# A change to a kernel

A Trainium2 kernel in Tile. Each change is traced through the code before it is run; then its result is given, and at the end why.

## The inputs

From the reference program:

~~~python
kernel_name = 'mk_conv_seq_d4_conv_nchw512_0ebaa5'
~~~

The reference program's inputs, by name, type and shape:

~~~text
x: float32 [8, 512, 32, 32]
L0_conv_gn_scale: float32 [512]
L0_conv_gn_bias: float32 [512]
L0_conv_qkv_w: float32 [1536, 512]
L0_conv_qkv_b: float32 [1536]
L0_conv_proj_w: float32 [512, 512]
L0_conv_proj_b: float32 [512]
L0_conv_inl_w: float32 [512, 512]
L0_conv_inl_b: float32 [512]
L1_conv_Wq: float32 [64, 512]
L1_conv_bq: float32 [64]
L1_conv_Wk: float32 [64, 512]
L1_conv_bk: float32 [64]
L1_conv_Wv: float32 [512, 512]
L1_conv_bv: float32 [512]
L2_conv_bias: float32 [512]
L2_conv_up_filter: float32 [12]
L2_conv_down_filter: float32 [12]
L3_conv_router_w: float32 [8, 512]
L3_conv_router_b: float32 [8]
L3_conv_w1: float32 [8, 128, 512, 1, 1]
L3_conv_w2: float32 [8, 128, 128, 3, 3]
L3_conv_w3: float32 [8, 512, 128, 1, 1]
L3_conv_g1: float32 [128]
L3_conv_b1: float32 [128]
L3_conv_m1: float32 [128]
L3_conv_v1: float32 [128]
L3_conv_g2: float32 [128]
L3_conv_b2: float32 [128]
L3_conv_m2: float32 [128]
L3_conv_v2: float32 [128]
L3_conv_g3: float32 [512]
L3_conv_b3: float32 [512]
L3_conv_m3: float32 [512]
L3_conv_v3: float32 [512]
~~~

## The kernel

This version passes the check below. Parts that the changes do not touch are left out, as marked.

~~~python
from contextlib import ExitStack, nullcontext
import concourse.bass as bass
import concourse.tile as tile
from concourse import mybir
from concourse.bass import ts
from concourse.masks import make_identity
from concourse._compat import with_exitstack
F32 = mybir.dt.float32
BF16 = mybir.dt.bfloat16
AF = mybir.ActivationFunctionType
ALU = mybir.AluOpType
AX = mybir.AxisListType
PSUM = bass.MemoryType.PSUM
DRAM = bass.MemoryType.DRAM
P = 128
B, C, H, W = 8, 512, 32, 32
S = H * W
CC = C // P
SC = S // P
HALF = 512
NH = 8
HD = C // NH
NE = 8
NTAP = 12
SQRT2 = 2.0 ** 0.5
UP, DN = 2 * W, W
QR = C // 2
WX = 2 * C + 9 * P
WU = 2 * C + 12 * P
PARTS = ("A11", "A12", "-A22", "S1", "S2", "S3", "S4")
BOUND = 1e20
def tile_conv_sequence(tc: tile.TileContext, a: dict, out: bass.AP):
    redo = tile_sequence(tc, a, out, False)
    with tc.If(redo > 0):
        tile_sequence(tc, a, out, True)
@with_exitstack
def tile_sequence(ctx: ExitStack, tc: tile.TileContext, a: dict, out: bass.AP, shifted: bool):
    nc = tc.nc
    run = "s" if shifted else "u"
    const = ctx.enter_context(tc.tile_pool(name=f"const_{run}", bufs=1))
    big = ctx.enter_context(tc.tile_pool(name=f"big_{run}", bufs=7))
    work = ctx.enter_context(tc.tile_pool(name=f"work_{run}", bufs=2))
    small = ctx.enter_context(tc.tile_pool(name=f"small_{run}", bufs=4))
    spill = ctx.enter_context(tc.tile_pool(name=f"spill_{run}", bufs=1, space=DRAM))
    ps_sc = ctx.enter_context(tc.tile_pool(name=f"ps_sc_{run}", bufs=2, space=PSUM))
    ps_tp = ctx.enter_context(tc.tile_pool(name=f"ps_tp_{run}", bufs=2, space=PSUM))
    ps_mm = ctx.enter_context(tc.tile_pool(name=f"ps_mm_{run}", bufs=2, space=PSUM))
    def big_tile(name, shape):
        return big.tile(shape, F32, tag="big", name=name)
    def bank(pool=None, name="mm"):
        pool = pool or ps_mm
        return pool.tile([P, HALF], F32, tag="bank", name=name)
    def tmp(name, n=HALF):
        if n == HALF:
            return work.tile([P, n], F32, tag="half", name=name, bufs=2)
        return work.tile([P, n], F32, tag="tmp", name=name, bufs=6)
    def sums(name):
        return work.tile([P, S], F32, tag="sums", name=name, bufs=2)
    def load_x(b):
        t = big_tile(f"x_{b}", [P, CC, S])
        for cc in range(CC):
            nc.sync.dma_start(t[:, cc, :], a["x"][b, ts(cc, P), :])
        return t
    x_next = load_x(0)
    ident = const.tile([P, P], F32, name="ident")
    make_identity(nc, ident)
    group_mean = const.tile([P, P], F32, name="group_mean")
# ... lines 68 to 70 left out
    eps = const.tile([P, 1], F32, name="eps")
    nc.vector.memset(eps, 1e-5)
    def load_const(key, pool=const):
        t = pool.tile(list(a[key].shape), F32, name=key, bufs=1)
        nc.gpsimd.dma_start(t, a[key])
        return t
    gn_scale, gn_bias = load_const("gn_scale"), load_const("gn_bias")
    qkv_b, inl_b, proj_b = load_const("qkv_b"), load_const("inl_b"), load_const("proj_b")
    ones = const.tile([P, P], F32, name="ones")
    nc.vector.memset(ones, 1.0)
    seen = const.tile([P, HALF], F32, name="seen")
    nc.vector.memset(seen, 0.0)
    NG = 2 * CC
    seen_sums = const.tile([P, B, 2 * NG], F32, name="seen_sums")
    nc.vector.memset(seen_sums, 0.0)
    v_row = const.tile([P, C], F32, name="v_row")
    qk1_b = const.tile([P, 1], F32, name="qk1_b")
    nc.gpsimd.dma_start(qk1_b[0:HD, :], a["bq"])
    nc.gpsimd.dma_start(qk1_b[HD:P, :], a["bk"])
    row_bias = const.tile([P, C], F32, name="row_bias")
    bias2 = tmp("bias2")
    up_h = const.tile([P, UP], F32, name="up_h")
    up_v = const.tile([P, UP], F32, name="up_v")
    dn_v = const.tile([P, DN], F32, name="dn_v")
    dn_h = const.tile([P, DN], F32, name="dn_h")
    def layer2_constants():
# ... lines 97 to 99 left out
        def scratch(name, n):
            used[0] += n
            assert used[0] <= S, used
            return setup[:, used[0] - n : used[0]]
        def count(name, pattern, base, per_partition):
            n = 1
            for _, k in pattern:
                n *= k
            t = scratch(name, n)
            nc.gpsimd.iota(
                t, pattern, base=base, channel_multiplier=per_partition,
                allow_small_or_imprecise_dtypes=True,
            )
            return t
# ... lines 114 to 123 left out
        def placed(name, idx, taps):
            n = idx.shape[1]
            t = scratch(f"placed_{name}", n)
            at = apart[:, 0 : n * NTAP].rearrange("p (n k) -> p n k", k=NTAP)
            wide = [t.unsqueeze(1).to_broadcast([P, n, NTAP]) for t in (tap, taps)]
            nc.vector.tensor_tensor(
                at, idx.unsqueeze(2).to_broadcast([P, n, NTAP]), wide[0], ALU.is_equal
            )
            nc.vector.tensor_tensor(at, at, wide[1], ALU.mult)
            nc.vector.tensor_reduce(t, at, AX.X, ALU.add)
            return t
        def turned(name, op, t):
            rows, n = op.shape[1], t.shape[1]
            wide = scratch(f"wide_{name}", P)
            nc.vector.tensor_copy(
                wide.rearrange("p (r k) -> p r k", k=n),
                t.unsqueeze(1).to_broadcast([P, P // n, n]),
            )
            ps = bank(ps_tp, f"turned_{name}")
            nc.tensor.transpose(ps[:, 0:rows], wide[0:rows, :], ident[0:rows, 0:rows])
            nc.vector.tensor_copy(op, ps[:, 0:rows])
        yield
        t = placed("up_h", at_up_h, taps_up)
        yield
        turned("up_h", up_h, t)
        yield
        t = placed("up_v", at_up_v, taps_up)
        yield
        turned("up_v", up_v, t)
        yield
        t = placed("dn_h", at_dn_h, taps_dn)
        yield
        turned("dn_h", dn_h, t)
        yield
        nc.vector.tensor_scalar_mul(dn_v, placed("dn_v", at_dn_v, taps_dn), SQRT2)
        yield
    across = [
        spill.tile([UP * H, QR], F32, name=f"across_{run}_{e}", tag=f"across_{e}") for e in range(2)
    ]
    back = [
        spill.tile([UP * H, QR], F32, name=f"back_{run}_{e}", tag=f"back_{e}") for e in range(2)
    ]
    def late_loads():
        nc.sync.dma_start(v_row, a["v_b"].partition_broadcast(P))
        nc.sync.dma_start(row_bias, a["bv"].partition_broadcast(P))
        nc.sync.dma_start(bias2, a["bias"].partition_broadcast(P))
    pooled = const.tile([P, CC, B], F32, name="pooled")
    router_w = const.tile([P, CC, NE], F32, name="router_w")
    router_b = const.tile([P, NE], F32, name="router_b")
    rw = const.tile([P, B, NE], F32, name="rw")
    mixed = [spill.tile([P, WX], F32, name=f"mixed_{run}_{b}", tag=f"mixed_{b}") for b in range(B)]
    def router_sums(b):
        parts = small.tile([P, CC, NE], F32, tag="parts", bufs=1, name=f"parts_{b}")
        nc.vector.tensor_tensor(
            parts, router_w, pooled[:, :, b].unsqueeze(2).to_broadcast([P, CC, NE]), ALU.mult
        )
        nc.vector.tensor_add(parts[:, 0:2, :], parts[:, 0:2, :], parts[:, 2:4, :])
        nc.vector.tensor_add(parts[:, 0, :], parts[:, 0, :], parts[:, 1, :])
        return parts[:, 0, :]
    def route(b, parts):
        ps = bank(ps_tp, f"router_{b}")
        nc.tensor.matmul(ps[:, 0:NE], ones, parts, start=True, stop=True)
        nc.vector.scalar_tensor_tensor(
            rw[:, b, :], ps[:, 0:NE], 1.0 / S, router_b, ALU.mult, ALU.add
        )
    def routed(b):
        nc.scalar.activation(rw[:, b, :], rw[:, b, :], AF.Sigmoid)
    def premix(b, halves=False):
        half, slots = NE // 2, 2
        read = big_tile(f"experts_{b}", [P, 2, NE, QR])
        pieces = [(at, min(QR, WX - at)) for at in range(0, WX, QR)]
        views, made = {}, {}
        def load(i):
            at, n = pieces[i]
            views[i] = [read[:, i % slots, ts(h, half), 0:n] for h in range(2)]
            nc.sync.dma_start(read[:, i % slots, :, 0:n], a["experts"][:, :, at : at + n])
        for i in range(slots):
            load(i)
        yield
        for i, (at, n) in enumerate(pieces):
            lo, hi = views.pop(i)
            def scaled(e):
                for h, t in enumerate((lo, hi)):
                    which = e + half * h
                    nc.scalar.activation(
                        t[:, e, :], t[:, e, :], AF.Copy, scale=rw[:, b, which : which + 1]
                    )
            def added(dst, x, y):
                nc.gpsimd.tensor_add(dst, x, y)
            if i % 2 == 0:
                acc = tmp(f"mix_{b}_{i}", S if halves else HALF)
            dst = acc[:, (i % 2) * QR : (i % 2) * QR + n]
            scaled(0)
            scaled(1)
            if halves:
                yield
            added(lo[:, 0:2, :], lo[:, 0:2, :], hi[:, 0:2, :])
            scaled(2)
            added(lo[:, 2, :], lo[:, 2, :], hi[:, 2, :])
            added(lo[:, 0, :], lo[:, 0, :], lo[:, 2, :])
            scaled(3)
            added(lo[:, 3, :], lo[:, 3, :], hi[:, 3, :])
            added(lo[:, 1, :], lo[:, 1, :], lo[:, 3, :])
            added(dst, lo[:, 0, :], lo[:, 1, :])
            if i % 2 == 1 or i == len(pieces) - 1:
                first = at + n - (i % 2 * QR + n)
                nc.gpsimd.dma_start(mixed[b][:, first : at + n], acc[:, 0 : at + n - first])
            if i + slots < len(pieces):
                load(i + slots)
            yield
    spilled = [spill.tile([C, S], F32, name=f"spill_{run}_{b}", tag=f"spill_{b}") for b in range(B)]
    def row_shifts(name, q, k, dst):
        neg_max = small.tile([P, SC], F32, tag="neg_max", name=f"neg_max_{name}")
        for ic in range(SC):
            ps = ps_sc.tile([P, S], F32, tag="scores", name=f"rows_{name}_{ic}")
            for h in range(2):
                nc.tensor.matmul(
                    ps[:, ts(h, HALF)], q[h][:, ts(ic, P)], k[h], start=True, stop=True
                )
            nc.vector.tensor_reduce(neg_max[:, ic : ic + 1], ps, AX.X, ALU.max, negate=True)
        ps = ps_sc.tile([P, S], F32, tag="scores", name=f"shift_{name}")
        for ic in range(SC):
            nc.tensor.transpose(ps[0:1, ts(ic, P)], neg_max[:, ic : ic + 1], ident)
        for d in dst:
            nc.vector.tensor_copy(d, ps[0:1, :])
    def scores_T(ps, k, q, shift):
        for r in range(2):
            nc.tensor.matmul(ps[r], k[r], q[r], start=True, stop=(shift is None))
        if shift is not None:
            for r in range(2):
                nc.tensor.matmul(
                    ps[r], ones[HD * r : HD * r + 1, :], shift[r], start=False, stop=True
                )
    def channel_stats(b, x):
        stats = sums(f"stats_{b}")[:, 0 : CC * 2 * 6].rearrange(
            "p (c h s) -> p c h s", c=CC, h=2
        )
        mv = small.tile([P, CC, 2], F32, tag="mv", bufs=2, name=f"mv_{b}")
        for cc in range(CC):
            for h in range(2):
                nc.vector.bn_stats(stats[:, cc, h, :], x[:, cc, ts(h, HALF)])
            nc.vector.bn_aggr(mv[:, cc, :], stats[:, cc, :, :].rearrange("p h s -> p (h s)"))
        return mv
    def norm_factors(b, mv, made):
        mean_c, var_c = mv[:, :, 0], mv[:, :, 1]
        ps = bank(ps_tp, f"gn_mean_{b}")
        nc.tensor.matmul(ps[:, 0:CC], group_mean, mean_c, start=True, stop=True)
        mean = small.tile([P, CC], F32, tag="gmean", bufs=2, name=f"gmean_{b}")
        nc.vector.tensor_copy(mean, ps[:, 0:CC])
        dev = small.tile([P, CC], F32, tag="gdev", bufs=2, name=f"gdev_{b}")
        nc.vector.tensor_sub(dev, mean_c, mean)
        nc.vector.tensor_mul(dev, dev, dev)
        nc.vector.tensor_add(dev, dev, var_c)
        yield
        ps = bank(ps_tp, f"gn_var_{b}")
        nc.tensor.matmul(ps[:, 0:CC], group_mean, dev, start=True, stop=True)
        mul = small.tile([P, CC], F32, tag="gmul", bufs=2, name=f"gmul_{b}")
        nc.scalar.activation(mul, ps[:, 0:CC], AF.Sqrt, bias=eps)
        nc.vector.reciprocal(mul, mul)
        nc.vector.tensor_mul(mul, mul, gn_scale)
        add = small.tile([P, CC], F32, tag="gadd", bufs=2, name=f"gadd_{b}")
        nc.vector.tensor_mul(add, mean, mul)
        nc.vector.tensor_sub(add, gn_bias, add)
        made.extend((mul, add))
        yield
    def group_norm(x, mul, add, eng):
        for cc in range(CC):
            at, by = x[:, cc, :], (mul[:, cc : cc + 1], add[:, cc : cc + 1])
            if eng is nc.vector:
                eng.tensor_scalar(at, at, *by, ALU.mult, ALU.add)
            else:
                eng.activation(at, at, AF.Identity, scale=by[0], bias=by[1])
    def project(ps, w, col, src, sh):
        for cc in range(CC):
            nc.tensor.matmul(
                ps, w[:, cc, col : col + P], src[:, cc, ts(sh, HALF)],
                start=(cc == 0), stop=(cc == CC - 1),
            )
    stored = {
        key: spill.tile([P, len(PARTS), 2, QR], F32, name=f"stored_{run}_{key}", tag=f"w_{key}")
        for key in ("q", "k", "v", "inl", "proj", "v1")
    }
    def weight(key, b):
        if not b:
            return weight_sums(key, *weight_quarters(key, tmp(f"raw_{key}", S)))
        t = wpool.tile([P, len(PARTS), 2, QR], F32, tag="w", name=f"w_{key}_{b}", bufs=3)
        nc.sync.dma_start(t, stored[key])
        return t
    def weight_quarters(key, raw):
        t = wpool.tile([P, len(PARTS), 2, QR], F32, tag="w", name=f"w_{key}_0", bufs=3)
        src = a["qkv_wT"][:, "qkv".index(key) * C :] if key in "qkv" else a[key + "_wT"]
        raw = raw.rearrange("p (a cc o) -> p a cc o", a=2, o=QR)
        a21, a22 = raw[:, 0], raw[:, 1]
        for dst, i, j in ((t[:, 0], 0, 0), (t[:, 1], 0, 1), (a21, 1, 0), (a22, 1, 1)):
            nc.sync.dma_start(
                dst, src[j * QR : j * QR + QR, i * QR : i * QR + QR].rearrange(
                    "(cc p) o -> p cc o", p=P
                )
            )
        return t, a21, a22
    def weight_sums(key, t, a21, a22, held=None):
        if held is not None:
            for i in (3, 5, 2):
                nc.gpsimd.tensor_copy(t[:, i, 0, 0:1], held)
        nc.gpsimd.tensor_add(t[:, 3], a21, a22)
        nc.gpsimd.tensor_sub(t[:, 4], t[:, 3], t[:, 0])
        nc.gpsimd.tensor_sub(t[:, 5], t[:, 0], a21)
        nc.gpsimd.tensor_sub(t[:, 6], t[:, 1], t[:, 4])
        nc.gpsimd.tensor_scalar(t[:, 2], a22, -1.0, None, ALU.mult)
        nc.gpsimd.dma_start(stored[key], t)
        return t
    def first_sums(t, a21, a22, held):
        nc.vector.tensor_copy(t[:, 3, 0, 0:1], held)
        nc.vector.tensor_add(t[:, 3], a21, a22)
        nc.vector.tensor_sub(t[:, 4], t[:, 3], t[:, 0])
    def first_rest(t, a21, a22):
        nc.vector.tensor_copy(t[:, 5, 0, 0:1], t[:, 4, 0, 0:1])
        nc.vector.tensor_sub(t[:, 5], t[:, 0], a21)
        nc.scalar.mul(t[:, 2], a22, -1.0)
        nc.vector.tensor_sub(t[:, 6], t[:, 1], t[:, 4])
        nc.gpsimd.dma_start(stored["q"], t)
        return t
    def sum_tiles(name):
        made = big_tile(f"T_{name}", [P, 8, HALF])
        at = ((0, 1), (7, 2), (6, 3), (5, 4))
        return [[made[:, i, :] for i in pair] for pair in at]
    def quarter_sum(t, src, cc, which):
        b11, b12 = src[:, cc, 0:HALF], src[:, cc, HALF:S]
        b21, b22 = src[:, cc + 2, 0:HALF], src[:, cc + 2, HALF:S]
        operands = ((b12, b11), (b22, t[0][cc]), (b22, b12), (t[1][cc], b21))
        for i in which:
            nc.vector.tensor_sub(t[i][cc], *operands[i])
    def quarter_sums(name, src):
        t = sum_tiles(name)
        for cc in range(2):
            quarter_sum(t, src, cc, range(4))
        return t
    def product(name, wt, src, sums_of, made, rows=False, within=None):
        banks = {"A": [bank(name=f"{name}_A{u}") for u in range(2)]}
        for key in "XY":
            two = ps_sc.tile([P, S], F32, tag="scores", name=f"{name}_{key}")
            banks[key] = [two[:, ts(u, HALF)] for u in range(2)]
        b11, b21, b22 = src[:, 0:2, 0:HALF], src[:, 2:4, 0:HALF], src[:, 2:4, HALF:S]
        order = (
            ("P1", "A", "A11", b11), ("C11", "A", "A12", b21), ("U2", "X", "S2", 1),
            ("U3", "X", "S3", 2), ("C22", "Y", "S1", 0), ("C21", "X", "-A22", 3),
            ("C12", "Y", "S4", b22),
        )
        for what, key, part, data in order:
# ... lines 373 to 375 left out
            else:
                data = [data[:, cc] for cc in range(2)]
            opens = what in ("P1", "U2", "C22")
            steps = [(u, s, cc) for u in range(2) for s in range(2 if rows else 1) for cc in range(2)]
            if within is not None and what == "U2":
                steps.sort(key=lambda step: step[2])
            for u, s, cc in steps:
# ... lines 383 to 394 left out
            for u in range(2):
                made(what, u, banks[key][u])
            yield
    def all_of(gen):
        for _ in gen:
            pass
    def pair_tmp(name):
        t = tmp(name, S)
        return [t[:, ts(u, HALF)] for u in range(2)]
    def channels(name, dst, bias):
        keep = {}
        def made(what, u, ps):
            lo, hi = bias[:, u : u + 1], bias[:, u + 2 : u + 3]
            first, second = slice(0, HALF), slice(HALF, S)
            if what in ("P1", "U2", "U3") and u == 0:
                keep[what] = pair_tmp(f"{name}_{what}")
            if what == "P1":
                nc.scalar.copy(keep["P1"][u], ps)
            elif what == "C11":
                nc.scalar.activation(dst[:, u, first], ps, AF.Identity, bias=lo)
            elif what in ("U2", "U3"):
                nc.vector.tensor_add(keep[what][u], ps, keep["P1"][u])
            else:
                at, add, term = {
                    "C22": (dst[:, u + 2, second], hi, "U3"),
                    "C21": (dst[:, u + 2, first], hi, "P1"),
                    "C12": (dst[:, u, second], lo, "U2"),
                }[what]
                nc.vector.scalar_tensor_tensor(at, ps, add, keep[term][u], ALU.add, ALU.add)
        return made
    def positions(name, dst, row=None):
        keep = {}
        def made(what, u, ps):
            def at(half, cols):
                return dst[:, 4 * half + 2 * u : 4 * half + 2 * u + 2, ts(cols, QR)]
            def two(t):
                return t.rearrange("p (s o) -> p s o", o=QR)
            def wide(cols):
                return row[:, ts(cols, QR)].unsqueeze(1).to_broadcast([P, 2, QR])
            ps = two(ps)
            if what in ("P1", "U2", "U3") and u == 0:
                keep[what] = pair_tmp(f"{name}_{what}")
                if what == "P1" and row is not None:
# ... lines 438 to 440 left out
            if what == "P1":
                if row is None:
                    nc.scalar.copy(first, ps)
                else:
                    nc.vector.tensor_add(first, ps, wide(0))
                    nc.vector.tensor_add(second, ps, wide(1))
            elif what == "C11":
                if row is None:
                    nc.scalar.copy(at(0, 0), ps)
                else:
                    nc.vector.tensor_add(at(0, 0), ps, wide(0))
            elif what in ("U2", "U3"):
                nc.vector.tensor_add(two(keep[what][u]), ps, first if what == "U2" else second)
            else:
                to, term = {
                    "C22": (at(1, 1), two(keep["U3"][u])),
                    "C21": (at(0, 1), second),
                    "C12": (at(1, 0), two(keep["U2"][u])),
                }[what]
                nc.vector.tensor_add(to, ps, term)
        return made
    def inner_step(name, hf):
        keep = {}
        def step(t, c, half):
            dst = hf[:, c, ts(half, HALF)]
            nc.vector.scalar_tensor_tensor(dst, t, 0.1, dst, ALU.mult, ALU.add)
        def tanh(t, ps, c):
            nc.scalar.activation(t, ps, AF.Tanh, bias=inl_b[:, c : c + 1])
        def made(what, u, ps):
            if what in ("P1", "C11", "U2", "U3") and u == 0:
                keep[what] = pair_tmp(f"{name}_{what}")
            if what == "P1":
                nc.scalar.copy(keep["P1"][u], ps)
            elif what == "C11":
                tanh(keep["C11"][u], ps, u)
                step(keep["C11"][u], u, 0)
            elif what in ("U2", "U3"):
                nc.vector.tensor_add(keep[what][u], ps, keep["P1"][u])
            else:
                term, c = {"C22": ("U3", u + 2), "C21": ("P1", u + 2), "C12": ("U2", u)}[what]
                t = keep[term][u]
                nc.vector.tensor_add(t, ps, t)
                tanh(t, t, c)
                if what == "C21":
                    step(t, c, 0)
                elif what == "C12":
                    step(t, c, 1)
                    step(keep["U3"][u], u + 2, 1)
        return made
    def residual(name, x):
        keep = {}
        def made(what, u, ps):
            x11, x12 = x[:, u, 0:HALF], x[:, u, HALF:S]
            x21, x22 = x[:, u + 2, 0:HALF], x[:, u + 2, HALF:S]
            lo, hi = proj_b[:, u : u + 1], proj_b[:, u + 2 : u + 3]
            if what == "P1":
                if u == 0:
                    keep["P1"] = pair_tmp(f"{name}_P1")
                nc.scalar.copy(keep["P1"][u], ps)
                return
            dst, add = {
                "C11": (x11, lo), "U2": (x12, lo), "U3": (x22, hi), "C21": (x21, hi),
                "C22": (x22, None), "C12": (x12, None),
            }[what]
            if add is None:
                nc.vector.tensor_add(dst, ps, dst)
            else:
                nc.vector.scalar_tensor_tensor(dst, ps, add, dst, ALU.add, ALU.add)
            t = keep["P1"][u]
            if what == "U2":
                nc.vector.tensor_add(x12, x12, t)
            elif what == "U3":
                lower = x[:, u + 2, :].rearrange("p (h n) -> p h n", h=2)
                nc.vector.tensor_add(
                    lower, lower, t.unsqueeze(1).to_broadcast([P, 2, HALF])
                )
        return made
    def queries(b, h, t, w):
        q = big_tile(f"q_{b}", [P, CC, S])
        return q, product(f"q_{b}", w["q"], h, t, channels(f"q_{b}", q, qkv_b[:, 0:CC]))
    def keys(b, h, t, w):
        k = big_tile(f"k_{b}", [P, CC, S])
        return k, product(
            f"k_{b}", w["k"], h, t, channels(f"k_{b}", k, qkv_b[:, CC : 2 * CC])
        )
    def values(b, h, t, w):
        v = big_tile(f"v_{b}", [P, SC, C])
        return v, product(f"v_{b}", w["v"], h, t, positions(f"v_{b}", v, v_row), rows=True)
    def early_exp(b):
        early = small.tile([P, 1], F32, tag="early", bufs=1, name=f"early_{b}")
        tc.keep_in_program_order(nc.scalar.activation(early, eps, AF.Exp))
    def first_qkv(h, w):
        made = []
        all_of(norm_factors(0, channel_stats(0, h), made))
        group_norm(h, *made, nc.vector)
        first_sums(*held["q"], h[:, CC - 1, 0:1])
        t = quarter_sums("h_0", h)
        w["q"] = first_rest(*held["q"])
        for key in "kv":
            w[key] = weight_sums(key, *held[key], t[3][1][:, 0:1])
        q, parts = queries(0, h, t, w)
        all_of(parts)
        nc.vector.tensor_add(row_bias, row_bias, bias2)
        w["inl"] = weight("inl", 0)
        k, parts = keys(0, h, t, w)
        for _ in range(2):
            next(parts)
        early_exp(0)
        all_of(parts)
        w["proj"] = weight("proj", 0)
        v, parts = values(0, h, t, w)
        all_of(parts)
        w["v1"] = weight("v1", 0)
        return q, k, v
    def layer0(b, q, k, v, w):
        hf = big_tile(f"hf_{b}", [P, CC, S])
        rows = [slice(HD * r, HD * r + HD) for r in range(2)]
        shifts = None
        if shifted:
            shifts = big_tile(f"shifts_{b}", [P, CC, S])
            for oc in range(CC):
                for r in range(2):
                    row_shifts(
                        f"{b}_{oc}_{r}", [q[rows[r], oc, :]] * 2,
                        [k[rows[r], oc, ts(h, HALF)] for h in range(2)],
                        [shifts[HD * r : HD * r + 1, oc, :]],
                    )
        groups = [(oc, sh) for sh in range(2) for oc in range(CC)]
        exps, accs, avs, copies = {}, {}, {}, {}
        def scores(t):
            g, jc = divmod(t, SC)
            oc, sh = groups[g]
            apart = t == 1
            if apart:
                ps = [bank(ps_tp, f"scores_{b}_{t}_{r}") for r in range(2)]
            else:
                pair = ps_sc.tile([P, S], F32, tag="scores", name=f"scores_{b}_{t}")
                ps = [pair[:, ts(r, HALF)] for r in range(2)]
            for r in range(2):
                for c in range(2):
                    nc.tensor.matmul(
                        ps[r][rows[c]],
                        k[rows[r], oc, jc * P + c * HD : jc * P + c * HD + HD],
                        q[rows[r], oc, ts(sh, HALF)],
                        start=True, stop=(shifts is None),
                    )
            if shifts is not None:
                for r in range(2):
                    for c in range(2):
                        nc.tensor.matmul(
                            ps[r][rows[c]], ones[HD * r : HD * r + 1, 0:HD],
                            shifts[HD * r : HD * r + 1, oc, ts(sh, HALF)],
                            start=False, stop=True,
                        )
            e = tmp(f"e_{b}_{t}", S)
            if apart:
                for r in range(2):
                    nc.scalar.activation(e[:, ts(r, HALF)], ps[r], AF.Exp, scale=HD ** -0.5)
            else:
                nc.scalar.activation(e, pair, AF.Exp, scale=HD ** -0.5)
            exps[t] = e
            if jc == 1:
                accs[g] = sums(f"acc_{b}_{g}")
                nc.vector.tensor_add(accs[g], exps[t - 1], e)
            elif 1 < jc < SC - 1:
                nc.vector.tensor_add(accs[g], accs[g], e)
            elif jc == SC - 1:
                nc.vector.scalar_tensor_tensor(
                    accs[g], accs[g], 1.0, e, ALU.mult, ALU.add,
# ... lines 610 to 629 left out
        def totalled(g):
            acc, ps = accs.pop(g), avs.pop(g)[0]
            for r in range(2):
                nc.tensor.matmul(
                    ps[rows[r]], ones[:, 0:HD], acc[:, ts(r, HALF)], start=True, stop=True
                )
            totals[g] = ps
            copies[g] = tmp(f"inv_{b}_{g}", HALF)
        def inverse(g, part):
            at = ts(part, QR)
            nc.vector.reciprocal(copies[g][:, at], totals[g][:, at])
        def scaled(g):
            oc, sh = groups[g]
            dst = hf[:, oc, ts(sh, HALF)]
            nc.vector.tensor_mul(dst, dst, copies[g])
        def copied(g):
            inv = copies.pop(g)
            nc.scalar.activation(
                inv, inv, AF.Copy, accum_out=seen_sums[:, b, NG + g : NG + g + 1]
            )
        def closing(g, at):
            if at == 0:
                totalled(g)
                inverse(g, 0)
            elif at == 1:
                inverse(g, 1)
            elif at == 2:
                scaled(g)
            elif at == 5:
                copied(g)
# ... lines 660 to 662 left out
        with tc.manual_schedule(engines={engines.PE, engines.DVE, engines.Activation}):
            for i in range(steps + lag):
# ... lines 665 to 669 left out
                if 0 <= g < last_g:
                    closing(g, at)
            t_hf = sum_tiles(f"hf_{b}_0")
            name = f"inl_{b}_0"
            def last_total():
                quarter_sum(t_hf, hf, 0, (0, 1))
                for at in range(3):
                    closing(last_g, at)
                quarter_sum(t_hf, hf, 1, (0, 1))
                quarter_sum(t_hf, hf, 0, (2, 3))
                quarter_sum(t_hf, hf, 1, (2, 3))
            inner = product(
                name, w["inl"], hf, t_hf, inner_step(name, hf), within=last_total
            )
            for _ in range(2):
                next(inner)
            copied(last_g)
        x = load_x(b)
        operators = layer2_constants() if b == 0 else iter(())
        next(operators, None)
        fixed = (mybir.EngineType.Activation, mybir.EngineType.SP)
        with tc.manual_schedule(engines=set(fixed)) if b else nullcontext():
            mixing = iter(())
            if b:
                routed(b - 1)
                mixing = premix(b - 1)
                next(mixing)
            slot = 0
            def mix():
                nonlocal slot
                slot += 1
                if slot % 3 == 2:
                    next(mixing, None)
            for _ in inner:
                mix()
            for it in (1, 2):
                t = quarter_sums(f"hf_{b}_{it}", hf)
                name = f"inl_{b}_{it}"
                parts = product(name, w["inl"], hf, t, inner_step(name, hf))
                for i, _ in enumerate(parts):
                    mix()
                    for _ in range(2 if i < 4 else 0):
                        next(operators, None)
            all_of(operators)
            if b + 1 < B:
                w["q"] = weight("q", b + 1)
            t = quarter_sums(f"hf_{b}_3", hf)
            for _ in product(f"proj_{b}", w["proj"], hf, t, residual(f"proj_{b}", x)):
                mix()
            all_of(mixing)
            if b + 1 < B:
                w["k"] = weight("k", b + 1)
        return x
    def layer1(b, x, w):
        qk = big_tile(f"qk1_{b}", [P, S + HALF])
        q, k = qk[:, 0:S], qk[:, S : S + HALF].rearrange("d (p j) -> d p j", j=P)
        rows = [slice(HD * r, HD * r + HD) for r in range(2)]
        t_x = quarter_sums(f"x_{b}", x)
        v = big_tile(f"v1_{b}", [P, SC, C])
        values = product(f"v1_{b}", w["v1"], x, t_x, positions(f"v1_{b}", v), rows=True)
        next(values)
        for sh in range(2):
            ps = bank(ps_tp, name=f"qk1_{b}_{sh}")
# ... lines 733 to 755 left out
        inv = small.tile([P, SC], F32, tag="inv1", bufs=2, name=f"inv1_{b}")
        accs = {}
        def scores(t):
# ... lines 759 to 769 left out
            if p == 1:
                accs[sh] = sums(f"acc1_{b}_{sh}")
                first = eT[sh][:, 0:2, :].rearrange("j r i -> j (r i)")
                nc.vector.tensor_add(accs[sh], first, e)
# ... lines 774 to 788 left out
        for _ in range(2):
            next(values)
        for first in range(0, SC, 2):
            for t in (first, first + 1):
                scores(t)
            next(values)
        all_of(values)
        if b + 1 < B:
            w["v"] = weight("v", b + 1)
# ... lines 798 to 806 left out
    def weighted_rows(b, eT, v, inv, y):
# ... lines 808 to 812 left out
        s1, s2, s3, s4 = extra[:, 0:4, :], extra[:, 4:8, :], a21, a12
        t1, t2 = (sums(f"T{i}_{b}").rearrange("p (j n) -> p j n", j=4) for i in (1, 2))
        t3, t4 = b12, b21
        def by_two(op, dst, one, two):
            for h in range(2):
                j = slice(2 * h, 2 * h + 2)
                op(dst[:, j], one[:, j], two[:, j])
        add, sub = nc.vector.tensor_add, nc.vector.tensor_sub
        banks = {"A": [bank(name=f"av1_{b}_A{u}") for u in range(2)]}
        for key in "XY":
            two = ps_sc.tile([P, S], F32, tag="scores", name=f"av1_{b}_{key}")
            banks[key] = [two[:, ts(u, HALF)] for u in range(2)]
        keep = {what: pair_tmp(f"av1_{b}_{what}") for what in ("P1", "U2", "U3")}
        def scaled(src, ic, col):
            for i in range(2):
                dst = y[:, ic + i, ts(col, QR)]
                nc.vector.scalar_tensor_tensor(
                    dst, src[:, ts(i, QR)], inv[:, ic + i : ic + i + 1], dst, ALU.mult, ALU.add
                )
        def made(what, u, ps):
            p1, u2, u3 = (keep[key][u] for key in ("P1", "U2", "U3"))
            if what == "P1":
                nc.scalar.copy(p1, ps)
            elif what == "C11":
                scaled(ps, 2 * u, 0)
            elif what == "U2":
                add(u2, ps, p1)
            elif what == "U3":
                add(u3, ps, p1)
            else:
# ... lines 843 to 851 left out
        for what, key, left, right in (
            ("P1", "A", a11, b11), ("C11", "A", a12, b21), ("U2", "X", s2, t2),
            ("U3", "X", s3, t3), ("C21", "X", a22, t4), ("C22", "Y", s1, t1),
            ("C12", "Y", s4, b22),
        ):
            for u in range(2):
                ps = banks[key][u]
                for s in range(2):
                    for j in range(4):
                        at = (2 * u + s) * P
                        nc.tensor.matmul(
                            ps[:, ts(s, QR)], left[:, j, at : at + P], right[:, j, :],
                            start=(what in ("P1", "U2", "C22") and s == 0 and j == 0),
                            stop=(s == 1 and j == 3), skip_group_check=True,
                        )
                made(what, u, ps)
                yield what, u
            if what == "C11":
                by_two(sub, s4, a12, s2)
                by_two(sub, t4, b21, t2)
    class Layer2:
        def __init__(self, b):
            self.b = b
            self.turned, self.back, self.fine = [None] * 2, [None] * 2, {}
            self.sent, self.coarse = [None] * 2, [None] * 2
        def wide(self, e, m, y, pools, copy):
            b, at = self.b, ts(e, QR)
            banks = []
            for i, pool in enumerate(pools):
                if pool is ps_sc:
                    pair = ps_sc.tile([P, S], F32, tag="scores", name=f"wide_{b}_{e}_{m}_{i}")
                    banks += [pair[:, ts(r, HALF)] for r in range(2)]
                else:
                    banks += [bank(pool, f"wide_{b}_{e}_{m}_{i}_{r}") for r in range(2)]
            for h in range(2):
                ic = 4 * m + 2 * h
                for r in range(4):
                    part = slice(W * r, W * r + W)
                    nc.tensor.matmul(
                        banks[r][HD * h : HD * h + HD, :], up_h[part, :], y[part, ic : ic + 2, at],
                        start=True, stop=True,
                    )
            dst = across[e].rearrange("(c h k) n -> h c (k n)", h=2, k=16)
            for r in range(0, 4, 2):
                t = tmp(f"wide_{b}_{e}_{m}_{r}", S)
                for i in range(2):
                    copy[r // 2](t[:, ts(i, HALF)], banks[r + i])
                first = (8 * m + 2 * r) * QR
                nc.sync.dma_start(dst[:, :, first : first + S], t)
        def turn(self, e):
            t = self.turned[e] = big_tile(f"turned_{self.b}_{e}", [P, 16, QR])
            src = across[e].rearrange("(j p) n -> p j n", p=P)
            for i in range(4):
                nc.sync.dma_start(t[:, ts(i, 4), :], src[:, ts(i, 4), :])
        def up(self, e, i):
            n = 4 * e + i
            pairs = []
            for p in range(2):
                if (2 * n + p) % 3 < 2:
                    pair = ps_sc.tile([P, S], F32, tag="scores", name=f"up_{self.b}_{n}_{p}")
# ... lines 912 to 939 left out
                    nc.tensor.matmul(
                        banks[s][W * g : W * g + W, :], dn_v[part, :],
                        fine[g // 2][part, ts(g % 2, HALF)], start=True, stop=True,
                    )
            for s in range(2):
                first = 4 * i + 2 * s
                copy = (nc.scalar.copy, nc.vector.tensor_copy)[s]
                copy(
                    self.sent[e][:, first : first + 2, :],
                    banks[s].rearrange("p (j n) -> p j n", n=QR),
                )
            dst = back[e].rearrange("(r g j) n -> g r (j n)", g=4, j=16)
            nc.sync.dma_start(dst[:, :, ts(i, S)], self.sent[e][:, ts(i, 4), :])
        def turn_back(self, e):
            t = self.back[e] = big_tile(f"back_{self.b}_{e}", [P, 16, QR])
            src = back[e].rearrange("(r p) n -> p r n", p=P)
            for i in range(2):
                nc.sync.dma_start(t[:, ts(i, 8), :], src[:, ts(i, 8), :])
        def narrow(self, e, i):
            pool = (ps_tp, ps_mm)[i]
            banks = [bank(pool, f"narrow_{self.b}_{e}_{i}_{r}") for r in range(2)]
            if i == 0:
                self.coarse[e] = []
            t = tmp(f"narrow_{self.b}_{e}_{i}", S)
            self.coarse[e].append(t.rearrange("p (r i n) -> p r i n", r=2, i=2))
            for q in range(4):
                for r in range(2):
                    part = slice(HD * r, HD * r + HD)
                    first = 8 * i + q
                    nc.tensor.matmul(
                        banks[r][W * q : W * q + W, :], dn_h[part, :],
                        self.back[e][part, first : first + 5 : 4, :], start=True, stop=True,
                    )
            for r in range(2):
                nc.vector.tensor_copy(t[:, ts(r, HALF)], banks[r])
        def channels(self, e, c, z=None):
            b, cc = self.b, 2 * e + c
            ps = ps_sc.tile([P, S], F32, tag="scores", name=f"zT_{b}_{cc}")
            for r in range(2):
                for i in range(2):
                    for k in range(2):
                        ic = 4 * r + 2 * i + k
                        nc.tensor.transpose(
                            ps[:, ts(ic, P)], self.coarse[e][i][:, r, k, ts(c, P)], ident
                        )
            t = tmp(f"z_{b}_{cc}", S) if z is None else z[:, cc, :]
            nc.scalar.activation(t, ps, AF.Copy, accum_out=pooled[:, cc, b : b + 1])
            if z is None:
                nc.sync.dma_start(spilled[b][ts(cc, P), :], t)
        def fine_passes(self):
            order = [(e, i) for e in range(2) for i in range(4)]
            lag = 2
            for n in range(len(order) + lag):
                if n < len(order):
                    self.up(*order[n])
                if n >= lag:
                    e, i = order[n - lag]
                    self.down(e, i)
                    if i == 3:
                        self.turn_back(e)
        def finish(self, z=None):
            self.narrow(0, 0)
            self.narrow(0, 1)
            self.narrow(1, 0)
            self.channels(0, 0, z)
            self.narrow(1, 1)
            self.channels(0, 1, z)
            self.channels(1, 0, z)
            self.channels(1, 1, z)
    engines = mybir.EngineType
    hand = {engines.PE, engines.DVE, engines.Activation, engines.SP}
    def between(b, eT, v, inv, y, x, w):
        two = Layer2(b)
        act, dve = nc.scalar.copy, nc.vector.tensor_copy
        with tc.manual_schedule(engines=hand):
            made, factors, stats = [], None, None
            for what, u in weighted_rows(b, eT, v, inv, y):
                if (what, u) == ("U2", 1):
                    stats = channel_stats(b + 1, x)
                elif (what, u) == ("U3", 1):
                    two.wide(0, 0, y, (ps_mm, ps_tp), (act, act))
                    factors = norm_factors(b + 1, stats, made)
                elif (what, u) == ("C21", 0):
                    next(factors)
                elif (what, u) == ("C22", 0):
                    next(factors)
                    two.wide(0, 1, y, (ps_mm, ps_tp), (act, act))
                    two.turn(0)
                elif (what, u) == ("C22", 1):
                    group_norm(x, *made, nc.scalar)
                    early_exp(b + 1)
            two.wide(1, 1, y, (ps_mm, ps_tp), (act, dve))
            t = quarter_sums(f"h_{b + 1}", x)
            q, parts = queries(b + 1, x, t, w)
            next(parts)
            two.wide(1, 0, y, (ps_sc, ps_tp), (act, act))
            two.turn(1)
            all_of(parts)
            w["inl"] = weight("inl", b + 1)
            two.fine_passes()
            k, parts = keys(b + 1, x, t, w)
            all_of(parts)
            w["proj"] = weight("proj", b + 1)
            two.finish()
            v, parts = values(b + 1, x, t, w)
            next(parts)
            sums_of = router_sums(b)
            next(parts)
            route(b, sums_of)
            all_of(parts)
            w["v1"] = weight("v1", b + 1)
        return q, k, v
    def last_across(b, eT, v, inv, y):
        two = Layer2(b)
        act, dve = nc.scalar.copy, nc.vector.tensor_copy
        with tc.manual_schedule(engines=hand):
            for what, u in weighted_rows(b, eT, v, inv, y):
                if (what, u) == ("U3", 1):
                    two.wide(0, 0, y, (ps_mm, ps_tp), (act, act))
                elif (what, u) == ("C22", 0):
                    two.wide(0, 1, y, (ps_mm, ps_tp), (act, act))
                    two.turn(0)
            two.wide(1, 1, y, (ps_mm, ps_tp), (act, dve))
            two.wide(1, 0, y, (ps_sc, ps_tp), (act, dve))
            two.turn(1)
        return two
    def last_layer2(b, two, freed):
        with tc.manual_schedule(engines=hand):
            two.fine_passes()
            freed(4)
            z = big_tile(f"z_{b}", [P, CC, S])
            two.finish(z)
            freed(6)
        return z
    with tc.tile_pool(name=f"weights_{run}", bufs=1) as wpool:
        w = {}
        held = {"q": weight_quarters("q", tmp("raw_q", S))}
        raw = big_tile("raw_kv", [P, 2, S])
        for i, key in enumerate("kv"):
            held[key] = weight_quarters(key, raw[:, i, :])
        w["qk1"] = wpool.tile([P, CC, P], F32, name="w_qk1")
        for i, key in enumerate(("q1_wT", "k1_wT")):
            nc.sync.dma_start(
                w["qk1"][:, :, ts(i, HD)], a[key].rearrange("(cc p) o -> p cc o", p=P)
            )
        late_loads()
        nc.gpsimd.dma_start(router_w, a["router_wT"].rearrange("(cc p) e -> p cc e", p=P))
        nc.gpsimd.dma_start(router_b, a["router_b"].partition_broadcast(P))
        q, k, v = first_qkv(x_next, w)
        for b in range(B):
            x = layer0(b, q, k, v, w)
            if b + 1 < B:
                x_next = load_x(b + 1)
            state = layer1(b, x, w)
            if b + 1 < B:
                q, k, v = between(b, *state, x_next, w)
            else:
                turned = last_across(b, *state)
    pool3 = ctx.enter_context(tc.tile_pool(name=f"layer3_{run}", bufs=2))
    def load_z(b):
        t = big_tile(f"z3_{b}", [P, CC, S])
        for cc in range(CC):
            nc.sync.dma_start(t[:, cc, :], spilled[b][ts(cc, P), :])
        return t
    bn = []
    for i in (1, 2, 3):
        g, be, m, v = (load_const(f"{c}{i}", pool3) for c in "gbmv")
        nc.scalar.activation(v, v, AF.Sqrt, bias=eps)
# ... lines 1108 to 1112 left out
    rim = pool3.tile([P, H + 2, W + 2], F32, bufs=1, name="rim")
    nc.gpsimd.memset(rim, 0.0)
    def load_weights(b):
        wt = pool3.tile([P, WU], F32, tag="weights", bufs=3, name=f"weights_{b}")
# ... lines 1117 to 1127 left out
    def transform_weights(b):
        u = wts[b][:, C : C + 12 * P].rearrange("p (y s o) -> p y s o", y=3, s=4)
        g0, g1, g2, even = (u[:, :, i, :] for i in range(4))
        nc.scalar.mul(g1, g1, 0.5)
        nc.vector.tensor_add(even, g0, g2)
        nc.vector.scalar_tensor_tensor(even, even, 0.5, g1, ALU.mult, ALU.subtract)
        nc.vector.scalar_tensor_tensor(g1, g1, 2.0, even, ALU.mult, ALU.add)
    def out_of_bounds():
        within = tmp("within")
        nc.vector.tensor_scalar(within, seen, BOUND, None, ALU.is_le)
        count = small.tile([P, 1], F32, tag="count", name="count")
        nc.vector.tensor_reduce(count, within, AX.X, ALU.add)
        columns = seen_sums.rearrange("p b g -> p (b g)")
        nc.vector.tensor_scalar(columns, columns, BOUND, None, ALU.is_le)
        count0 = small.tile([P, 1], F32, tag="count0", name="count0")
        nc.vector.tensor_reduce(count0, columns, AX.X, ALU.add)
        nc.vector.tensor_add(count, count, count0)
        return count
    def within_bound(count):
        ps = bank(ps_tp, "within")
        nc.tensor.matmul(ps[0:1, 0:1], count, ones[:, 0:1], start=True, stop=True)
        redo = small.tile([P, 1], mybir.dt.int32, tag="redo", name="redo")
        nc.vector.tensor_scalar(redo[0:1, :], ps[0:1, 0:1], P * (HALF + B * 2 * NG) - 0.5, None, ALU.is_lt)
        return redo
    def c1(b, g):
        ps = bank(ps_tp, name=f"c1_{b}_{g}")
        project(ps, wts[b][:, 0:C].rearrange("p (cc o) -> p cc o", o=P), 0, zs[b], g)
        nc.scalar.activation(
            rim[:, 1 + 16 * g : 17 + 16 * g, 1 : W + 1],
            ps.rearrange("p (h w) -> p h w", w=W),
            AF.Relu, bias=bn[0][1], scale=bn[0][0],
        )
    def spread(b):
        d = [rim[:, :, k : k + W - 1 : 2] for k in range(4)]
        t = pool3.tile([P, 4, (H + 2) * W // 2], F32, tag="spread", bufs=1, name=f"spread_{b}")
        to = [t[:, i, :].rearrange("p (h w) -> p h w", w=W // 2) for i in range(4)]
        nc.vector.tensor_add(to[1], d[1], d[2])
        nc.vector.tensor_sub(to[3], d[3], d[1])
        nc.vector.tensor_sub(to[2], d[2], d[1])
        nc.vector.tensor_sub(to[0], d[0], d[2])
        return t
    def c2(b, ps, i, start, stop):
        slot = (0, 1, 3, 2)[i]
        for ky in range(3):
            at = C + (4 * ky + slot) * P
            nc.tensor.matmul(
                ps, wts[b][:, at : at + P], spreads[b][:, i, 16 * ky : 16 * ky + HALF],
                start=(start and ky == 0), stop=(stop and ky == 2), skip_group_check=True,
            )
    def c3(b, h2):
        z = zs[b]
        banks = []
        for oc in range(CC):
            if oc == 2:
                banks.append([bank(ps_tp, f"c3_{b}_{oc}_{i}") for i in range(2)])
            else:
                pair = ps_sc.tile([P, S], F32, tag="scores", name=f"c3_{b}_{oc}")
                banks.append([pair[:, ts(i, HALF)] for i in range(2)])
                banks[oc].append(pair)
        def multiply(oc, i, part=0, parts=1):
            at, n = C + 12 * P + oc * P, HALF // parts
            nc.tensor.matmul(
                banks[oc][i][:, ts(part, n)], wts[b][:, at : at + P],
                h2[:, ts(i, HALF)][:, ts(part, n)], start=True, stop=True,
            )
# ... lines 1193 to 1222 left out
    def freed(t):
        if t == 4:
            zs[0] = load_z(0)
            wts[0] = load_weights(0)
            wts[1] = load_weights(1)
        elif t == 6:
            zs[1] = load_z(1)
# ... lines 1230 to 1232 left out
    with tc.manual_schedule(engines={engines.PE, engines.DVE, engines.Activation}):
# ... lines 1234 to 1239 left out
        mixing = premix(B - 1, halves=True)
        next(mixing)
        route(B - 1, sums_last)
        routed(B - 1)
        for b in range(B):
# ... lines 1245 to 1254 left out
            for _ in range(2):
                next(mixing, None)
            c2(b, odd, 3, True, True)
            c2(b, main, 2, False, False)
# ... lines 1259 to 1272 left out
            if more:
                spreads[b + 1] = spread(b + 1)
            next(mixing, None)
            if b + 3 == B:
                wts[b + 2] = load_weights(b + 2)
# ... lines 1278 to 1287 left out
    def chunks(v):
        return v.reshape(-1, P).T
    def row(v):
        return v.reshape(-1)
# ... lines 1292 to 1322 left out
def kernel(**inputs):
# ... lines 1324 to 1330 left out
    for name, v in _layout({k: _np.asarray(v) for k, v in inputs.items()}).items():
        arrays[f"in_{name}_dram"] = v
        args[name] = nc.dram_tensor(
            f"in_{name}_dram", v.shape, _mybir.dt.from_np(v.dtype), kind="ExternalInput"
        ).ap()
    out = nc.dram_tensor("out_0_dram", (B, C, S), F32, kind="ExternalOutput").ap()
# ... lines 1337 to 1341 left out
~~~

## The check

Each version is built for the chip and then run in the instruction-level simulator with its race detector on. The run must end, and the outputs must be finite and agree with the reference within bounds. A version can fail by a data race, a semaphore race, a deadlock, NaN or inf, wrong values, a read of memory that it has not written, or a refusal by the build. The simulator fills memory that was never written with NaN and refuses most reads of bytes that still belong to an earlier tile. Tile gives a tile its slot at its first write; tiles of one tag take their slots in the order in which the code first writes them, while other ready work may be reordered; a deadlock over slots is found when the kernel is built.

## Change 1, to the kernel above

~~~diff
--- before.py
+++ after.py
@@ -255,15 +255,13 @@
                     ps[r], ones[HD * r : HD * r + 1, :], shift[r], start=False, stop=True
                 )
     def channel_stats(b, x):
-        stats = sums(f"stats_{b}")[:, 0 : CC * 2 * 6].rearrange(
-            "p (c h s) -> p c h s", c=CC, h=2
-        )
+        stats = small.tile([P, CC, 2, 6], F32, tag="stats", bufs=1, name=f"stats_{b}")
         mv = small.tile([P, CC, 2], F32, tag="mv", bufs=2, name=f"mv_{b}")
         for cc in range(CC):
             for h in range(2):
                 nc.vector.bn_stats(stats[:, cc, h, :], x[:, cc, ts(h, HALF)])
             nc.vector.bn_aggr(mv[:, cc, :], stats[:, cc, :, :].rearrange("p h s -> p (h s)"))
-        return mv
+            yield mv
     def norm_factors(b, mv, made):
         mean_c, var_c = mv[:, :, 0], mv[:, :, 1]
         ps = bank(ps_tp, f"gn_mean_{b}")
@@ -531,7 +529,9 @@
         tc.keep_in_program_order(nc.scalar.activation(early, eps, AF.Exp))
     def first_qkv(h, w):
         made = []
-        all_of(norm_factors(0, channel_stats(0, h), made))
+        for mv in channel_stats(0, h):
+            pass
+        all_of(norm_factors(0, mv, made))
         group_norm(h, *made, nc.vector)
         first_sums(*held["q"], h[:, CC - 1, 0:1])
         t = quarter_sums("h_0", h)
@@ -1012,13 +1012,13 @@
         two = Layer2(b)
         act, dve = nc.scalar.copy, nc.vector.tensor_copy
         with tc.manual_schedule(engines=hand):
-            made, factors, stats = [], None, None
+            made, factors, stats = [], None, channel_stats(b + 1, x)
             for what, u in weighted_rows(b, eT, v, inv, y):
-                if (what, u) == ("U2", 1):
-                    stats = channel_stats(b + 1, x)
+                if (what, u) in (("C11", 1), ("U2", 0), ("U2", 1), ("U3", 0)):
+                    mv = next(stats)
                 elif (what, u) == ("U3", 1):
                     two.wide(0, 0, y, (ps_mm, ps_tp), (act, act))
-                    factors = norm_factors(b + 1, stats, made)
+                    factors = norm_factors(b + 1, mv, made)
                 elif (what, u) == ("C21", 0):
                     next(factors)
                 elif (what, u) == ("C22", 0):
@@ -1029,7 +1029,10 @@
                     group_norm(x, *made, nc.scalar)
                     early_exp(b + 1)
             two.wide(1, 1, y, (ps_mm, ps_tp), (act, dve))
-            t = quarter_sums(f"h_{b + 1}", x)
+            t = sum_tiles(f"h_{b + 1}")
+            for which in ((0, 1), (2, 3)):
+                for cc in range(2):
+                    quarter_sum(t, x, cc, which)
             q, parts = queries(b + 1, x, t, w)
             next(parts)
             two.wide(1, 0, y, (ps_sc, ps_tp), (act, act))
~~~

### Trace

1. The diff, hunk by hunk.
 - `channel_stats`: `stats` leaves work tag "sums" (two slots of 4096 bytes) for pool `small`, tag "stats", `bufs=1`, shape [P, 4, 2, 6]. `return mv` becomes `yield mv` inside the `cc` loop.
 - `first_qkv`: the generator is run out and the last `mv` goes to `norm_factors`.
 - `between`, first part: the generator is made up front and advanced at (C11,1), (U2,0), (U2,1), (U3,0). `norm_factors` takes `mv`.
 - `between`, second part: `quarter_sums` becomes `sum_tiles` plus `quarter_sum` calls, halves (0,1) for both `cc`, then (2,3). It touches the big tile `T_h_{b+1}` and reads `x`.

2. Does the generator yield often enough, and is `mv` complete when used? CC = 512 // 128 = 4, so there are four yields. In `weighted_rows` the printed product order is P1, C11, U2, U3, C21, C22, C12, each with `yield what, u` for u = 0, 1. The pairs therefore arrive as (P1,0), (P1,1), (C11,0), (C11,1), (U2,0), (U2,1), (U3,0), (U3,1), and so on.
 First `next` at (C11,1): both tiles are made, cc = 0 is filled. (U2,0): cc = 1. (U2,1): cc = 2. (U3,0): cc = 3. At (U3,1) `norm_factors(b + 1, mv, made)` only creates a generator; its body first runs at (C21,0). All four columns of `mv` have their `bn_aggr` by then. The `if`/`elif` keys are disjoint, so no trip is shadowed. No StopIteration arises, as a fifth `next` never occurs.

3. The batch-0 path: `for mv in channel_stats(0, h): pass` leaves `mv` bound to the one tile, with all columns written. `norm_factors(0, mv, made)` reads it afterwards. `mv` is a local name in both functions and no closure needs it. This matches the old return value.

4. Shapes of the new tile. `stats[:, cc, h, :]` is [P, 6], as under the old view. `stats[:, cc, :, :].rearrange("p h s -> p (h s)")` joins two adjacent runs of 6 into 12. It is F32 in SBUF, written and read by VectorE only, so the operand is legal. `bn_stats` writes h = 0 and h = 1 before `bn_aggr` of the same `cc` reads them; Tile tracks that read-after-write and gives it its wait. No byte is read unwritten.

5. One slot for tag "stats": could b + 2 wait for ever on b + 1? The last access to the tile of b + 1 is its fourth `bn_aggr`, at (U3,0) of `between(b)`. The next first write is at (C11,1) of `between(b+1)`, one whole batch later in code order. Batch 0's tile ends in `first_qkv`, before `between(0)`. `mv` has two slots; batch b + 1's last read is `tensor_add(dev, dev, var_c)` at (C21,0). That also precedes any reuse.

6. Tag "sums" without the stats tile. Previously the sequence in `between` was T1, T2 (both in `weighted_rows`), stats, then layer 0's `acc_{b}_{g}`. Now it is T1, T2, then `acc`. T2 is read by U2's matmuls and by `by_two(sub, t4, b21, t2)`; T1's last printed read is C22. The first `acc` write is in the following `layer0`, after `weighted_rows` has ended. Two slots serve it, with one contender fewer. `layer1`'s `acc1` tiles come before T1, T2 as they did, and their last readers are partly unseen but are not moved by the diff.

7. Moving `bn_stats` earlier on a hand-ordered VectorE queue: can (C11,1) block on data that needs later VectorE work? Inside `between` the engines in `hand` keep program order, so a stuck `bn_stats` stalls everything behind it. Its only inputs are `x[:, 0, ...]`, the tile from `x_next = load_x(b + 1)`. That call stands before `layer1(b, x, w)`. The tag "big" is first written in code order, so the load takes its slot ahead of `qk1_{b}`, `v1_{b}` and the T tile of `layer1`. `weighted_rows` multiplies `v`, that is `v1_{b}`, so x's slot was obtained before any product exists. The SP queue: `weight("v", b + 1)` comes later in code; with three slots in tag "w" and order inl, proj, v1, q, k, v, it waits for `v1` of batch b, whose last use is in `layer1`. Even if that load went ahead of an x transfer, it does not depend on C11. There is no cycle.

8. Neighbours of the added instructions on VectorE. At (C11,1) the sequence is `scaled(ps, 2, 0)`, the bn work for cc 0, then, on resumption, `by_two(sub, s4, a12, s2)` and `by_two(sub, t4, b21, t2)`. The bn work touches only `x`, `stats`, `mv`. S4 is needed by C12, T4 by C21, both later in PE order. U2's matmuls need s2, t2, which the left-out setup or `weighted_rows` lines make; no bn work stands between a maker and itself. At (U2,0), U2's u = 1 matmuls precede `made("U2", 1)` on VectorE only through the bank, which no bn instruction holds. The reordering is a delay, with no cyclic wait.

9. Is x altered before its statistics? `group_norm(x, *made, nc.scalar)` runs at (C22,1), after all four trips, and writes x in place on ScalarE. `bn_stats` on VectorE reads x earlier; the write-after-read is tracked by access history. Values are those of the raw x, as before.

10. The new quarter-sum order. For `which = (0, 1)`, cc = 0: t[0][0] = b12 − b11, t[1][0] = b22 − t[0][0]. Then cc = 1 alike. For (2, 3): t[2][cc] = b22 − b12, t[3][cc] = t[1][cc] − b21. t[0] and t[1] are written before being read. All eight [P, 512] parts of the tile are written: pairs (0,1), (7,2), (6,3), (5,4) cover 0 to 7. All of it is traced before `queries(b + 1, x, t, w)`, so each matmul sees its writer. The one big tile is still allocated at the same place among big tiles, before `q_{b+1}`.

11. Space. The printed tiles per partition come to: big 7 × 16384 = 114688; work 6 × 4096 + 2 × 2048 + 2 × 4096 = 36864; weights 3 × 14336 + 2048 = 45056; const about 9624 (taking `qkv_b` as 48); small about 564 before and 756 after (4 × 2 × 6 × 4 = 192 more). About 6000 bytes remain. In layer 3, weights 30720 + spread 8704 + rim 4624 = 44048 replace the 45056, with small extras from `load_const`. Left-out lines could hold more, but 192 bytes is little against the gap.

12. PSUM: no bank moves. `gn_mean` and `gn_var` still take `ps_tp` banks at (C21,0) and (C22,0), and `two.wide(0, 0, ...)` stays at (U3,1).

13. Weighing. No certain or possible fault was found. Lines of `weighted_rows` that are left out could matter for the slots of T1 and T2, where the change removes a demand. The riskiest new access is `bn_stats` on `x` at (C11,1), and `x_next = load_x(b + 1)` before `layer1` closes it. The forecast is that the version passes.

Verdict before the run: it passes the check (chance of passing: 93 in 100).

### Result

The version passed the check. It also gave the right result on a Trainium2 chip.

## Why change 1 passed

A near version deadlocked:

~~~text
DeadlockException: Deadlock detected!
Tile stats_1_1962 (needed by I-1964, InstBNStats from kernel.py::264) is waiting for a slot of tag 'sums' of pool 'work_u' (bufs=2); all of that tag's slots are held by T1_0_1903, T2_0_1904.
If the tiles on a line above must be live at the same time, raise bufs= for their tag or give some of them another tag.
  line 1342, in kernel: with _tile.TileContext(nc) as tc:
~~~

From that version to this one:

~~~diff
--- before.py
+++ after.py
@@ -256,7 +256,5 @@
                 )
     def channel_stats(b, x):
-        stats = sums(f"stats_{b}")[:, 0 : CC * 2 * 6].rearrange(
-            "p (c h s) -> p c h s", c=CC, h=2
-        )
+        stats = small.tile([P, CC, 2, 6], F32, tag="stats", bufs=1, name=f"stats_{b}")
         mv = small.tile([P, CC, 2], F32, tag="mv", bufs=2, name=f"mv_{b}")
         for cc in range(CC):
~~~

The place most likely to break is the first `bn_stats` at `("C11", 1)`, which `between` now issues two yields earlier than the old `("U2", 1)`. At that yield T1 and T2, the two `sums` tiles of `weighted_rows`, are both live. T2 is still to be read by `by_two(sub, t4, b21, t2)`, which runs only after the generator resumes, and by the U2 matmuls. T1 is still to be read by C22.

What keeps it right is `stats = small.tile([P, CC, 2, 6], F32, tag="stats", bufs=1, ...)`: the statistics no longer ask for a slot of `sums`.

The near version differs only in that line. There `stats_1` asks for tag `sums` (bufs=2), and the message says `T1_0` and `T2_0` hold all its slots. VectorE is in `hand`, so it keeps program order: the waiting `bn_stats` stands ahead of the `by_two` that reads T2, and T2 cannot be released before that read. The message names the tiles; this cycle is read from the code.

In the kernel before the change, stats at `("U2", 1)` came after T2's last printed reads, which freed a slot. The deciding rule, two slots for three live tiles, comes from the message and the code.

The trace in hindsight. Steps 5 and 6 decided it: the one "stats" slot is reused a whole batch later, and "sums" keeps T1 and T2 "with one contender fewer". Step 6 lists T2's readers, among them the `by_two` that the near version's `bn_stats` would have been queued ahead of on VectorE, though it does not draw that cycle. Step 13 named the read of `x` as riskiest; the near run shows the slot demand was. Step 8 rested on left-out lines for the makers of s2 and t2, step 11 on an assumed 48 bytes for `qkv_b` and on unseen layer 3 lines; the pass settles that the build found space and no deadlock. Step 11's sums recount to 206988 and about 6000 bytes left.

To carry over. When an instruction on a hand-ordered engine is moved earlier, check the first write of its tile against every live tile of the same tag: if every holder's last read comes later on that engine, or waits for work queued there behind that write, a tag with no spare slot deadlocks at the build.
